# A change to a kernel

A Trainium2 kernel in raw Bass. Each change is traced through the code before it is run; then its result is given, and at the end why.

## The inputs

From the reference program:

~~~python
kernel_name = 'mk_recurrent_d1_jaxref_r4_699e76'
~~~

The reference program's inputs, by name, type and shape:

~~~text
L0_attn_x: float32 [4, 512, 512]
L0_attn_wq: float32 [2048, 512]
L0_attn_wk: float32 [512, 512]
L0_attn_wv: float32 [512, 512]
L0_attn_wo: float32 [512, 2048]
L0_ffn_gate_w: float32 [512, 1536]
L0_ffn_up_w: float32 [512, 1536]
L0_ffn_down_w: float32 [1536, 512]
L0_ffn_gate_scale: float32 [1536]
L0_ffn_up_scale: float32 [1536]
L0_ffn_down_scale: float32 [512]
~~~

## The kernel

This version passes the check below. Parts that the changes do not touch are left out, as marked.

~~~python
from contextlib import ExitStack
import concourse.bass as bass
from concourse import mybir
F32 = mybir.dt.float32
F32R = mybir.dt.float32r
BF16 = mybir.dt.bfloat16
I32 = mybir.dt.int32
ALU = mybir.AluOpType
ACT = mybir.ActivationFunctionType
P = 128
NB, S, D = 4, 512, 512
H, HKV, DH = 16, 4, 128
FF = 1536
EPS = 1e-5
KT = D // P
TT = S // P
MT = FF // P
NG = HKV
HG = H // HKV
PT = 1 + HG
ROT = DH // 2
HALF = S // 2
BLOCKS = [(2, 0, 2, 2, 2), (2, 2, 2, 2, 2), (3, 0, HG, 3, 1), (0, 0, HG, 1, 1), (1, 0, HG, 1, 1), (0, 0, HG, 0, 1)]
NBL = len(BLOCKS)
OTILES = [(slice(0, 2), slice(HALF, S)), (slice(2, 4), slice(HALF, S)),
          (slice(0, HG), slice(P, 2 * P)), (slice(0, HG), slice(0, P))]
ODONE = [2, 2, 4, 5]
OF_BLOCK = [0, 1, None, 2, 2, 3]
NOT = len(OTILES)
LAG = 3
VD = HALF // P
QD = HG // 2
SC = QD
NEL = SC + NBL
SRING = 5
HEAD = 3
RRING = 3
FLAG = 2
FRING = 3
PARTS = 3
XRING = 6
ORDER = [1, 2, 3, 0]
LGROUPS = [(0, 2), (2, 4), (4, 8), (8, 12), (12, 16)]
SLABS = 2
WRING = 3
WHOLE = PARTS * KT * P
GU = 2 * KT * P
PIECES = ([(m, c * KT * P, (c + 1) * KT * P) for c0, c1 in ((0, 2), (2, PARTS)) for m in range(SLABS) for c in range(c0, c1)]
          + [(m, 0, WHOLE) for m in range(SLABS, MT)])
NPIECES = len(PIECES)
UNITS = [(s, m) for m in range(MT) for s in (0, 1)] + [(s, m) for s in (2, 3) for m in range(MT)]
NU = len(UNITS)
UNIT = {sm: u for u, sm in enumerate(UNITS)}
TRING = 3
QK = 1 + HG
VT_AT = {(2, m): 2 * TT + m for m in range(TT)} | {(3, m): 3 * TT + m for m in range(TT)}
NV = NB * TT
VSLOT = 2
VFIRST = 4
SPILL = 4
LND = 4
DECAY_JOBS = [(2, 0), (2, 1), (0, 0), (0, 1), (1, 0), (1, 1), (3, 0), (3, 1)]
REFETCH = {2: 0, 3: 1, 4: 0, 5: 1}
VD_AT = {}
for x, t in enumerate((1, 3, 5, 7, 9, 11, 13, 15)):
    for half in range(2):
        VD_AT[2 + (t + half) // MT, (t + half) % MT] = (x, half)
AW_FROM = 6
WARM = 14
WARM_MORE = 4
EXP_MASK = 0x7F800000
F8_SCALE = 1.5 * 2.0**20
F8_FLOOR = 1.5 * 2.0**14
def attention_mlp_kernel(nc, x_nat, x_t, attn_w, wv_tab, out_w, mlp_w, scales, rope_tab, decay_tab, q_decay_tab,
                         k_decay_tab, ident_in, out):
    ctx = ExitStack()
    with ctx:
        sem = lambda name: ctx.enter_context(nc.semaphore(name))
        def sb(name, shape, dt=F32, scope=ctx):
            return scope.enter_context(nc.sbuf_tensor(name, shape, dt))
        v_dram = nc.dram_tensor("v_split", (NB, NG, P, 2, TT, DH), F32, kind="Internal").ap()
        vd_dram = nc.dram_tensor("v_decayed", (NB, NG, P, VD, 2, S), F32, kind="Internal").ap()
        xn_dram = nc.dram_tensor("xn_split", (NB, P, 2, KT, S), F32, kind="Internal").ap()
        g_dram = nc.dram_tensor("mlp_gate", (KT, P, NB * S), F32, kind="Internal").ap()
# ... lines 85 to 111 left out
        wv = sb("wv", [P, 2, KT, NG * DH], F32R, scope=mlp)
# ... lines 113 to 119 left out
        mv = sb("mv", [P, NB * TT, 2], scope=mlp)
# ... lines 121 to 123 left out
        rstd = sb("rstd", [P, NB * TT], scope=mlp)
        nmr = sb("nmr", [P, NB * TT], scope=mlp)
        mlp.close()
        wv_raw = f_all[:, MT - KT:MT, :]
# ... lines 128 to 145 left out
        bank = [ctx.enter_context(nc.psum_tensor(f"bank{i}", [P, 512], F32)) for i in range(8)]
# ... lines 147 to 153 left out
        def st_bank(n):
            return bank[7] if is_first(n) else bank[3]
        def o_bank(i, last):
            return bank[4] if last and i == NOT - 1 else o_ps[i]
        tail_ps = [bank[5], bank[0], bank[3], bank[1], bank[2], bank[6]]
        SHORT = 4
        ON_DVE = (3, 5)
        TAIL = [(0, slice(HALF, S)), (1, slice(HALF, S)), (2, slice(0, S)), (3, slice(0, S)), (0, slice(0, HALF)), (1, slice(0, HALF))]
        def tail_in(u):
            return tail_sb[:, :, u, :]
        def proj_bank(n, tile):
            return ([bank[4], bank[5], bank[6], bank[4], bank[5]] if is_first(n) else proj_ps)[tile]
        kt_ps = bank[7]
        def v_bank(v):
            return bank[4 + v] if v < TT else bank[v - TT] if v < 2 * TT else bank[7]
        def v_slot(v):
            return v_first[v % VFIRST // 2][:, v % 2] if v < 2 * TT else vs[:, v % VSLOT]
        def v_ring(v):
            return (v % VFIRST, v // VFIRST) if v < 2 * TT else (VFIRST + v % VSLOT, (v - 2 * TT) // VSLOT)
        def xn_of(s):
            return xn12[:, s - 1] if s in (1, 2) else xn0[:]
        x_in = [sem(f"x_in{i}") for i in range(XRING)]
# ... lines 176 to 179 left out
        aw_in = sem("aw_in"); ow_in = sem("ow_in"); gate_out = sem("gate_out"); xn_out = sem("xn_out"); xn_out0 = sem("xn_out0")
        fin_ld = [sem(f"fin_ld{u}") for u in range(KT)]
        stored = [sem(f"stored{u}") for u in range(KT)]
        tail_ld = [sem(f"tail_ld{u}") for u in range(KT)]; tail_stored = sem("tail_stored")
        warm_d = sem("warm_d")
        stats_d = sem("stats_d"); aggr_d = sem("aggr_d"); var_d = sem("var_d"); pow_c = sem("pow_c"); pow_d = sem("pow_d")
        floor_c = sem("floor_c"); newton = sem("newton"); rstd_d = sem("rstd_d")
        normed = sem("normed"); ln_t = sem("ln_t"); ln_hi = sem("ln_hi"); ln_lo = sem("ln_lo")
        k_exp = sem("k_exp"); k_made = sem("k_made"); k_neg = sem("k_neg"); w_ready = sem("w_ready")
        gu_done = sem("gu_done"); silu_d = sem("silu_d"); f_d = sem("f_d"); f_hi = sem("f_hi"); f_lo = sem("f_lo")
        down_d = sem("down_d"); gate_d = sem("gate_d")
        aw_hi = sem("aw_hi"); aw_lo = sem("aw_lo"); ow_hi = sem("ow_hi"); ow_lo = sem("ow_lo")
        proj_d = sem("proj_d"); turned = sem("turned"); rot_d = sem("rot_d"); qk_sum = sem("qk_sum")
        qk_hi = sem("qk_hi"); qk_lo = sem("qk_lo")
        wv_in = [sem(f"wv_in{k}") for k in range(KT)]; wv_hi = sem("wv_hi"); wv_lo = sem("wv_lo")
        v_d = sem("v_d"); v_hi = sem("v_hi"); v_lo = sem("v_lo")
# ... lines 196 to 207 left out
        def ln_ps(i):
            return bank[i % TT] if i < 2 * TT else bank[7]
        def ready(m, down=False):
            if m < SLABS:
                return 2 * SLABS + m + 1 if down else 2 * m + 2
            return PARTS * SLABS + 2 * (m - SLABS) + (2 if down else 1)
        def slot(e):
            return (e + VD) % SRING
        def prior(n, e):
            return n * NEL + (e - SRING + 1 if e >= SRING else e + SRING - NEL + 1 if e < NEL - SRING else e - NEL + 1)
        def run_steps(eng, step):
            def group(g, final):
                step(g * NB, g, 0, start=True, final=final)
                with eng.Fori(1, NB - 1) as b:
                    step(b + g * NB, g, b, final=final)
                step(g * NB + (NB - 1), g, NB - 1, edge=not final, final=final, last=final)
            group(0, False)
            with eng.Fori(1, NG - 1) as g:
                group(g, False)
            group(NG - 1, True)
        @block.sync
        def _(sp):
            def load_x(i):
                if i >= XRING:
                    sp.wait_ge(ln_t, i - XRING + 1)
                sp.dma_start(stage[:, i % XRING, :], x_nat[ORDER[i // TT], :, i % TT, :]).then_inc(x_in[i % XRING], 16)
            def load_piece(q):
                m, c0, c1 = PIECES[q]
                sp.dma_start(wst[:, m, c0:c1], mlp_w[m, :, c0:c1]).then_inc(w_first[q], 16)
            def load_w(m):
                if m >= WRING:
                    sp.wait_ge(w_ready, ready(m - WRING, down=True))
                sp.dma_start(wst[:, m % WRING, :], mlp_w[m]).then_inc(w_in[m % WRING], 16)
            def spill_xn(s):
                sp.wait_ge(ln_lo, TT * (s + 1))
                sp.dma_start(xn_dram[ORDER[s]], xn_of(s).bitcast(F32)).then_inc(xn_out0 if s == 0 else xn_out, 16)
            def spill_last(i):
                a, k = i // 2, i % 2 * 2
                sp.wait_ge(ln_lo, NB * TT)
                sp.dma_start(xn_dram[ORDER[NB - 1], :, a, k:k + 2, :], xn0[:, a, k:k + 2, :].bitcast(F32)).then_inc(xn_out, 16)
            def store_gates(s):
                for d in range(KT):
                    sp.wait_ge(gate_d, s * KT + d + 1)
                    sp.dma_start(g_dram[d, :, bass.ts(ORDER[s], S)], gout[:, d, :]).then_inc(gate_out, 16)
            def load_decay(g):
                sp.dma_start(decay[:], decay_tab[g]).then_inc(decay_in, 16)
                sp.dma_start(q_decay[:], q_decay_tab[g]).then_inc(decay_in, 16)
            def load_aw(g):
                sp.dma_start(stage[:, 0:PT, :], attn_w[g]).then_inc(aw_in, 16)
            def store_v(v):
                s, j = divmod(v, TT)
                sp.wait_ge(v_lo, v + 1)
                for part in range(2):
                    sp.dma_start(v_dram[ORDER[s], :, :, part, j, :].rearrange("g p e -> p g e"),
                                 v_slot(v)[:, part]).then_inc(v_out[v_ring(v)[0]], 16)
# ... lines 263 to 273 left out
            def store_vd(x, half):
                s, j = DECAY_JOBS[x]
                for g in (2 * half, 2 * half + 1):
                    y = NG * x + g
                    sp.wait_ge(vd_lo, y + 1)
                    sp.dma_start(vd_dram[ORDER[s], g, :, j], vd_split[:, y % 2].bitcast(F32)).then_inc(vd_out[y % 2], 16)
            for i in range(TT):
                load_x(i)
            sp.dma_start(ident[:], ident_in).then_inc(ident_sem, 16)
            for k in range(KT):
                sp.dma_start(wv_raw[:, k, :], wv_tab[:, k, :]).then_inc(wv_in[k], 16)
            for i in range(TT, 2 * TT):
                load_x(i)
            load_piece(0)
            load_piece(1)
            sp.dma_start(scale_sb[:], scales).then_inc(const_in, 16)
            sp.dma_start(k_decay[:], k_decay_tab).then_inc(k_decay_in, 16)
# ... lines 291 to 336 left out
            def load_v(b, g):
                sp.dma_start(v_r[:].bitcast(F32), v_dram[b, g]).then_inc(v_in, 16)
            def load_vd(b, g):
                sp.dma_start(vd_r[:].bitcast(F32), vd_dram[b, g]).then_inc(vd_in, 16)
# ... lines 341 to 344 left out
            def load_xn(n, b):
                sp.wait_ge(proj_d, n * PT + PT)
                sp.dma_start(xn0[:].bitcast(F32), xn_dram[b]).then_inc(xn_in, 16)
            def load_fin(b, u):
                if b >= 1:
                    sp.wait_ge(stored[u], 16 * b)
                sp.dma_start(fin[:, u, 0, :], x_t[u, :, bass.ts(b, S)]).then_inc(fin_ld[u], 16)
                sp.dma_start(fin[:, u, 1, :], g_dram[u, :, bass.ts(b, S)]).then_inc(fin_ld[u], 16)
            def store_fin(b, u):
                sp.wait_ge(fin_d, b * KT + u + 1)
                sp.dma_start(out[u, :, bass.ts(b, S)], fin[:, u, 0, :]).then_inc(stored[u], 16)
# ... lines 356 to 394 left out
            def load_tail(u):
                tokens = slice((NB - 1) * S, NB * S)
                if u == 0:
                    sp.wait_ge(proj_d, NG * NB * PT)
                sp.dma_start(tail_in(u)[:, 0, :], x_t[u, :, tokens]).then_inc(tail_ld[u], 16)
                sp.dma_start(tail_in(u)[:, 1, :], g_dram[u, :, tokens]).then_inc(tail_ld[u], 16)
            def last_stores():
                for k, (u, cols) in enumerate(TAIL):
                    if k in (2, 3):
                        store_fin(NB - 2, k)
                    sp.wait_ge(tail_d, k + 1)
                    sp.dma_start(out[u, :, (NB - 1) * S + cols.start:(NB - 1) * S + cols.stop],
                                 tail_in(u)[:, 0, cols]).then_inc(tail_stored, 16)
# ... lines 408 to 413 left out
            for u in range(KT):
                sp.wait_ge(stored[u], 16 * (NB - 1))
            sp.wait_ge(tail_stored, 16 * len(TAIL))
        @block.scalar
        def _(act):
            def norm(i):
                act.wait_ge(rstd_d, i // TT + 2)
                act.activation(stage[:, i % XRING, :], stage[:, i % XRING, :], ACT.Identity,
                               bias=nmr[:, i:i + 1], scale=rstd[:, i:i + 1]).then_inc(normed, 1)
            def norm_hi(i):
                s, j = divmod(i, TT)
                act.wait_ge(ln_t, i + 1)
                if i == 3 * TT:
                    act.wait_ge(xn_out0, 16)
                act.copy(xn_of(s)[:, 0, :, bass.ts(j, P)],
                         ln_ps(i)[:].rearrange("p (k c) -> p k c", k=KT)).then_inc(ln_hi, 1)
            def w_floor(q):
                m, c0, c1 = PIECES[q]
                act.wait_ge(k_exp, q + 1)
                act.activation(mag[:, c0:c1], mag[:, c0:c1], ACT.Relu, bias=floor_b[:],
                               scale=F8_SCALE).then_inc(k_made, 1)
            def silu_gate(s, m):
                u = UNIT[s, m]
# ... lines 437 to 443 left out
                dst = fz0[:, m % 2, :] if s == 0 else f_all[:, m, :]
                act.activation(dst, gu_ps[(2 * u) % 3][:], ACT.Silu, scale=scale_sb[:, m:m + 1]).then_inc(silu_d, 1)
            def fuse_hi(e):
                s, m = divmod(e, MT)
                act.wait_ge(f_d, UNIT[s, m] + 1)
                if e >= FRING:
                    act.wait_ge(down_d, e - FRING + 1)
                src = fz0[:, m % 2, :] if s == 0 else f_all[:, m, :]
                act.copy(fsplit[:, e % FRING, 0, :], src).then_inc(f_hi, 1)
            def gates(s, d0=0, d1=KT):
                act.wait_ge(down_d, s * MT + MT)
                if s >= 1:
                    act.wait_ge(gate_out, s * (16 * KT))
                for d in range(d0, d1):
                    act.activation(gout[:, d, :], down_ps[d][:], ACT.Silu,
                                   scale=scale_sb[:, 2 * MT + d:2 * MT + d + 1]).then_inc(gate_d, 1)
            def aw_split_hi(g, t):
                act.wait_ge(aw_in, g * 16 + 16)
                act.copy(aw[:, 0, t, :, :], stage[:, t, :]).then_inc(aw_hi, 1)
            def wv_split_hi(k):
                act.wait_ge(wv_in[k], 16)
                act.copy(wv[:, 0, k, :], wv_raw[:, k, :]).then_inc(wv_hi, 1)
            def v_round(v):
                act.wait_ge(v_d, v + 1)
                r, use = v_ring(v)
                if use >= 1:
                    act.wait_ge(v_out[r], 32 * use)
                if v == 2 * TT:
                    act.wait_ge(w_ready, ready(MT - 1, down=True))
                elif v in (2 * TT + 2, 2 * TT + 3):
                    act.wait_ge(raw_d, v - 2 * TT - 1)
                elif v >= 3 * TT:
                    act.wait_ge(raw_d, v - 3 * TT + 5)
                act.copy(v_slot(v)[:, 0].bitcast(F32R), v_bank(v)[:].rearrange("p (g e) -> p g e", g=NG)).then_inc(v_hi, 1)
            def vd_round(x, half):
                for g in (2 * half, 2 * half + 1):
                    y = NG * x + g
                    act.wait_ge(vd_m, y + 1)
                    if y >= 2:
                        act.wait_ge(vd_out[y % 2], 16 * (y // 2))
                    act.copy(vd_split[:, y % 2, 0, :], vd_sb[:, y % 2, :]).then_inc(vd_hi, 1)
            act.preload_act_table(ACT.Silu)
            wv_split_hi(0)
            norm_hi(0)
            for k in range(1, KT):
                wv_split_hi(k)
            for i in range(1, TT):
                norm_hi(i)
            for v in range(TT):
                v_round(v)
            for i in range(TT, 2 * TT):
                norm_hi(i)
            act.wait_ge(floor_c, 1)
            w_floor(0)
            w_floor(1)
            v_round(TT)
            v_round(TT + 1)
            w_floor(2)
            w_floor(3)
# ... lines 503 to 547 left out
            def ow_split_hi(g, h):
                act.wait_ge(ow_in, g * 16 + 16)
                if h == 0:
                    act.wait_ge(out_d, g * (NB * KT) + KT)
                act.copy(ow[:, 0, h, :], stage[:, h, :]).then_inc(ow_hi, 1)
            def qk_round(n, r):
                first = is_first(n)
                act.wait_ge(qk_sum, n * QK + r + 1)
                if not first:
                    act.wait_ge(score_d, n * NBL)
                dst = k_r[:, 0, :] if r == 0 else q_r[:, 0, r - 1, :]
                act.copy(dst, rot1[:, r % RRING, :]).then_inc(qk_hi, 1)
# ... lines 560 to 569 left out
            def kn_round(n):
                act.wait_ge(kt_d, n + 1)
                act.copy(kn_r[:, 0, :, :], kt_ps[:, 0:HALF].rearrange("p (t e) -> p t e", t=VD)).then_inc(kn_hi, 1)
            def st_round(n):
                act.wait_ge(state_d, n + 1)
                act.copy(st_r[:, 0, :, :], st_bank(n)[:].rearrange("p (h e) -> p h e", h=HG)).then_inc(st_hi, 1)
# ... lines 576 to 608 left out
            def o_round(n, i, last=False):
                act.wait_ge(d_used, n * NEL + SC + ODONE[i] + 1)
                if i == 0:
                    act.wait_ge(out_d, n * KT + KT)
                hs, qs = OTILES[i]
                act.copy(o_r[:, 0, hs, qs], o_bank(i, last)[:].rearrange("p (h c) -> p h c", h=hs.stop - hs.start)).then_inc(o_hi, 1)
# ... lines 615 to 655 left out
        def _(dve):
            def tile_stats(i):
                dve.wait_ge(x_in[i % XRING], 16 * (i // XRING + 1))
                dve.bn_stats(stats[:, i, :], stage[:, i % XRING, :]).then_inc(stats_d, 1)
            def mean_var(grp):
                i0, i1 = LGROUPS[grp]
                dve.wait_ge(stats_d, i1)
                for i in range(i0, i1):
                    dve.bn_aggr(mv[:, i, :], stats[:, i, :]).then_inc(aggr_d, 1)
                dve.wait_ge(aggr_d, i1)
                dve.tensor_scalar(rs[:, 0, i0:i1], mv[:, i0:i1, 1], EPS, None, ALU.add).then_inc(var_d, 1)
            def inv_std(grp):
                i0, i1 = LGROUPS[grp]
                c = 2 * grp + max(0, grp - 3)
                guess = rs[:, 1, i0:i1]
                dve.wait_ge(pow_d, grp + 1)
                dve.tensor_tensor(rs[:, 2, i0:i1], guess, rs[:, 0, i0:i1], ALU.mult).then_inc(newton, 1)
                dve.wait_ge(newton, c + 1)
                dve.scalar_tensor_tensor(out=rs[:, 3, i0:i1], in0=rs[:, 2, i0:i1], scalar=-0.5, in1=guess,
                                         op0=ALU.mult, op1=ALU.mult).then_inc(newton, 1)
                dve.wait_ge(newton, c + 2)
                done = rstd_d if i1 <= 2 * TT else newton
                dve.scalar_tensor_tensor(out=rstd[:, i0:i1], in0=rs[:, 3, i0:i1], scalar=1.5, in1=guess,
                                         op0=ALU.add, op1=ALU.mult).then_inc(done, 1)
                if i1 <= 2 * TT:
                    return
                dve.wait_ge(newton, c + 3)
                dve.scalar_tensor_tensor(out=nmr[:, i0:i1], in0=mv[:, i0:i1, 0], scalar=-1.0, in1=rstd[:, i0:i1],
                                         op0=ALU.mult, op1=ALU.mult).then_inc(rstd_d, 1)
            def norm(i):
                dve.wait_ge(rstd_d, 1 if i < LGROUPS[0][1] else 2 if i < LGROUPS[1][1] else 3)
                dve.tensor_scalar(stage[:, i % XRING, :], stage[:, i % XRING, :], mv[:, i, 0:1], rstd[:, i:i + 1],
                                  ALU.subtract, ALU.mult).then_inc(normed, 1)
            def norm_lo(i):
                s, j = divmod(i, TT)
                dve.wait_ge(ln_hi, i + 1)
                hi, lo = (xn_of(s)[:, part, :, bass.ts(j, P)] for part in range(2))
                dve.tensor_tensor(lo, ln_ps(i)[:].rearrange("p (k c) -> p k c", k=KT), hi.bitcast(F32),
                                  ALU.subtract).then_inc(ln_lo, 1)
            def w_exponent(q):
                m, c0, c1 = PIECES[q]
                if m < SLABS:
                    dve.wait_ge(w_first[q], 16)
                else:
                    dve.wait_ge(w_in[m % WRING], 16 * ((m - SLABS) // WRING + 1))
                if m >= SLABS:
                    dve.wait_ge(w_ready, ready(m - 1, down=True))
                elif m == 1:
                    dve.wait_ge(w_ready, ready(0, down=True) if c0 >= GU else c0 // (KT * P) + 1)
                dve.tensor_scalar(mag[:, c0:c1].bitcast(I32), wst[:, m % WRING, c0:c1].bitcast(I32),
                                  EXP_MASK, None, ALU.bitwise_and).then_inc(k_exp, 1)
            def w_round(q):
                m, c0, c1 = PIECES[q]
                dve.wait_ge(k_made, q + 1)
                dve.scalar_tensor_tensor(out=wst[:, m % WRING, c0:c1], in0=mag[:, c0:c1], scalar=F8_FLOOR,
                                         in1=wst[:, m % WRING, c0:c1], op0=ALU.add, op1=ALU.subtract).then_inc(k_neg, 1)
                dve.wait_ge(k_neg, q + 1)
                if c0 < GU:
                    top = min(c1, GU)
                    dve.scalar_tensor_tensor(out=gu_w[:, m].rearrange("p a k c -> p (a k c)")[:, c0:top],
                                             in0=mag[:, c0:top], scalar=F8_FLOOR, in1=wst[:, m % WRING, c0:top],
                                             op0=ALU.add, op1=ALU.subtract).then_inc(w_ready, 1)
                if c1 > GU:
                    dve.scalar_tensor_tensor(out=dn_w[:, m].rearrange("p k c -> p (k c)"), in0=mag[:, GU:c1], scalar=F8_FLOOR,
                                             in1=wst[:, m % WRING, GU:c1], op0=ALU.add, op1=ALU.subtract).then_inc(w_ready, 1)
            def fuse(s, m):
                u = UNIT[s, m]
                f = fz0[:, m % 2, :] if s == 0 else f_all[:, m, :]
                dve.wait_ge(gu_done, 2 * u + 2)
                dve.wait_ge(silu_d, u + 1)
                dve.scalar_tensor_tensor(out=f, in0=gu_ps[(2 * u + 1) % 3][:], scalar=scale_sb[:, MT + m:MT + m + 1],
                                         in1=f, op0=ALU.mult, op1=ALU.mult).then_inc(f_d, 1)
            def wv_split_lo(k):
                dve.wait_ge(wv_hi, k + 1)
                dve.tensor_tensor(wv[:, 1, k, :], wv_raw[:, k, :], wv[:, 0, k, :].bitcast(F32), ALU.subtract).then_inc(wv_lo, 1)
            def v_rest(v):
                dve.wait_ge(v_hi, v + 1)
                dve.tensor_tensor(v_slot(v)[:, 1].bitcast(F32R), v_bank(v)[:].rearrange("p (g e) -> p g e", g=NG),
                                  v_slot(v)[:, 0], ALU.subtract).then_inc(v_lo, 1)
            def vd_mult(x, half):
                s, j = DECAY_JOBS[x]
                if half == 0:
                    if x in REFETCH:
                        dve.wait_ge(v_back[x % VSLOT], 32 if x in (2, 3) else 64)
                    else:
                        dve.wait_ge(v_lo, s * TT + j + 1)
                    dve.tensor_tensor(v_raw[:, x % 2], vs[:, x % VSLOT, 0], vs[:, x % VSLOT, 1], ALU.add).then_inc(raw_d, 1)
                dve.wait_ge(raw_d, x + 1)
                for g in (2 * half, 2 * half + 1):
                    y = NG * x + g
                    if y >= 2:
                        dve.wait_ge(vd_lo, y - 1)
                    dve.tensor_tensor(vd_sb[:, g % 2, :].rearrange("p (h e) -> p h e", h=HG),
                                      v_raw[:, x % 2, g, :].unsqueeze(1).broadcast_to([P, HG, DH]),
                                      k_decay[:, g, j, :].unsqueeze(2).broadcast_to([P, HG, DH]), ALU.mult).then_inc(vd_m, 1)
            def vd_rest(x, half):
                for g in (2 * half, 2 * half + 1):
                    y = NG * x + g
                    dve.wait_ge(vd_hi, y + 1)
                    dve.tensor_tensor(vd_split[:, y % 2, 1, :], vd_sb[:, y % 2, :], vd_split[:, y % 2, 0, :].bitcast(F32),
                                      ALU.subtract).then_inc(vd_lo, 1)
            def aw_split_lo(g, t):
                dve.wait_ge(aw_hi, g * PT + t + 1)
                dve.tensor_tensor(aw[:, 1, t, :, :],
                                  stage[:, t, :].rearrange("p (k c) -> p k c", k=KT),
                                  aw[:, 0, t, :, :].bitcast(F32), ALU.subtract).then_inc(aw_lo, 1)
            dve.memset(acc[:, 0, 0, :], 0.0).then_inc(warm_d, 1)
            tile_stats(0)
            tile_stats(1)
            mean_var(0)
            tile_stats(2)
            inv_std(0)
            norm(0)
            norm(1)
            tile_stats(3)
            mean_var(1)
            norm_lo(0)
            inv_std(1)
            norm(2)
            norm(3)
            norm_lo(1)
            wv_split_lo(0)
            wv_split_lo(1)
            norm_lo(2)
            norm_lo(3)
            wv_split_lo(2)
            wv_split_lo(3)
            for i in range(TT, 2 * TT):
                tile_stats(i)
            mean_var(2)
            inv_std(2)
            for i in range(TT, 2 * TT):
                norm(i)
            v_rest(0)
            for i in range(TT, 2 * TT):
                norm_lo(i)
            w_exponent(0)
            w_exponent(1)
# ... lines 794 to 808 left out
            fuse(0, 0)
            w_exponent(5)
            w_round(5)
            w_exponent(6)
            fuse(1, 0)
            for m in range(1, MT):
                if m + 1 < MT:
                    w_round(PARTS * SLABS + m + 1 - SLABS)
                fuse(0, m)
                if m + 2 < MT:
                    w_exponent(PARTS * SLABS + m + 2 - SLABS)
                if m in (4, 5):
                    tile_stats(2 * TT + 2 * (m - 4))
                    tile_stats(2 * TT + 2 * (m - 4) + 1)
                if m == 5:
                    mean_var(3)
                if m == 6:
                    inv_std(3)
                if 7 <= m < 7 + TT:
                    norm_lo(2 * TT + m - 7)
                fuse(1, m)
            dve.wait_ge(k_decay_in, 16)
            for s in (2, 3):
                for m in range(MT):
                    if s == 2 and m < 2:
                        tile_stats(3 * TT + 2 * m)
                        tile_stats(3 * TT + 2 * m + 1)
                    if s == 2 and m == 1:
                        mean_var(4)
                    if s == 2 and m == 2:
                        inv_std(4)
                    if (s, m) in VD_AT:
                        vd_mult(*VD_AT[s, m])
                    fuse(s, m)
                    if (s, m) in VD_AT:
                        vd_rest(*VD_AT[s, m])
                    if (s, m) in VT_AT:
# ... lines 846 to 850 left out
            def ow_split_lo(g, h):
                dve.wait_ge(ow_hi, g * HG + h + 1)
                dve.tensor_tensor(ow[:, 1, h, :], stage[:, h, :], ow[:, 0, h, :].bitcast(F32),
                                  ALU.subtract).then_inc(ow_lo, 1)
# ... lines 855 to 870 left out
            def qk_rest(n, r):
                dve.wait_ge(qk_hi, n * QK + r + 1)
                dst, hi = (k_r[:, 1, :], k_r[:, 0, :]) if r == 0 else (q_r[:, 1, r - 1, :], q_r[:, 0, r - 1, :])
                dve.tensor_tensor(dst, rot1[:, r % RRING, :], hi.bitcast(F32), ALU.subtract).then_inc(qk_lo, 1)
            def q_decay_head(n, h):
                e = h // 2
                if h % 2 == 0:
                    if_later(n, lambda: dve.wait_ge(d_lo, prior(n, e)))
                dve.tensor_tensor(d_sb[:, slot(e), bass.ts(h % 2, HALF)], rot1[:, (h + 1) % RRING, HALF:S],
                                  q_decay[:, h, :], ALU.mult).then_inc(q_decayed, 1)
            def kn_rest(n):
                dve.wait_ge(kn_hi, n + 1)
                dve.tensor_tensor(kn_r[:, 1, :, :], kt_ps[:, 0:HALF].rearrange("p (t e) -> p t e", t=VD),
                                  kn_r[:, 0, :, :].bitcast(F32), ALU.subtract).then_inc(kn_lo, 1)
            def st_rest(n):
                dve.wait_ge(st_hi, n + 1)
                dve.tensor_tensor(st_r[:, 1, :, :], st_bank(n)[:].rearrange("p (h e) -> p h e", h=HG),
                                  st_r[:, 0, :, :].bitcast(F32), ALU.subtract).then_inc(st_lo, 1)
# ... lines 889 to 918 left out
            def o_rest(n, i, last=False):
                dve.wait_ge(o_hi, n * NOT + i + 1)
                hs, qs = OTILES[i]
                dve.tensor_tensor(o_r[:, 1, hs, qs], o_bank(i, last)[:].rearrange("p (h c) -> p h c", h=hs.stop - hs.start),
                                  o_r[:, 0, hs, qs].bitcast(F32), ALU.subtract).then_inc(o_lo, 1)
            def accumulate(n, g, b, u):
                dve.wait_ge(out_d, n * KT + KT + u + 1)
                if is_first(g):
                    dve.tensor_copy(acc[:, b, u, :], out_ps[u][:]).then_inc(acc_d, 1)
                    return
                dve.tensor_tensor(acc[:, b, u, :], out_ps[u][:], acc[:, b, u, :], ALU.add).then_inc(acc_d, 1)
            def finish(n, b, u):
                dve.wait_ge(acc_d, n * KT + KT + u + 1)
                dve.wait_ge(fin_ld[u], b * 32 + 32)
                dve.tensor_tensor(fin[:, u, 1, :], acc[:, b, u, :], fin[:, u, 1, :], ALU.mult).then_inc(fin_p, 1)
                dve.wait_ge(fin_p, b * KT + u + 1)
                dve.tensor_tensor(fin[:, u, 0, :], fin[:, u, 1, :], fin[:, u, 0, :], ALU.add).then_inc(fin_d, 1)
            def last_rest(n, e):
                dve.wait_ge(d_hi, n * NEL + e + 1)
                dve.tensor_tensor(d_r[:, slot(e), 1, :], d_sb[:, slot(e), :],
                                  d_r[:, slot(e), 0, :].bitcast(F32), ALU.subtract).then_inc(last_lo, 1)
            def short_piece(k):
                u, cols = TAIL[k]
                width = cols.stop - cols.start
                x, gate = tail_in(u)[:, 0, cols], tail_in(u)[:, 1, cols]
                dve.wait_ge(tail_out, k + 1)
                dve.wait_ge(pre_d, k - SHORT + 1)
                dve.tensor_tensor(gate, tail_ps[k][:, 0:width], gate, ALU.mult).then_inc(tail_p, 1)
                dve.wait_ge(tail_p, k + 1)
                dve.tensor_tensor(x, gate, x, ALU.add).then_inc(tail_d, 1)
# ... lines 949 to 961 left out
                def collect(u):
                    accumulate(n, g, b, u)
                    if final and u < KT - 2:
                        finish(n, b, u)
# ... lines 966 to 1014 left out
        def _(pool):
            pool.memset(floor_b[:], -F8_FLOOR).then_inc(floor_c, 1)
            pool.memset(minus_half[:], -0.5).then_inc(pow_c, 1)
            pool.wait_ge(pow_c, 1)
            def power(grp):
                i0, i1 = LGROUPS[grp]
                pool.wait_ge(var_d, grp + 1)
                pool.tensor_tensor(rs[:, 1, i0:i1], rs[:, 0, i0:i1], minus_half[:, 0:i1 - i0], ALU.pow).then_inc(pow_d, 1)
            def fuse_rest(e):
                s, m = divmod(e, MT)
                src = fz0[:, m % 2, :] if s == 0 else f_all[:, m, :]
                pool.wait_ge(f_hi, e + 1)
                pool.tensor_tensor(fsplit[:, e % FRING, 1, :], src, fsplit[:, e % FRING, 0, :].bitcast(F32),
                                   ALU.subtract).then_inc(f_lo, 1)
            power(0)
            power(1)
            power(2)
            for m in range(MT):
                fuse_rest(m)
                if m == 5:
                    power(3)
            fuse_rest(MT)
            for s in (2, 3):
                for m in range(MT):
                    fuse_rest((s - 1) * MT + m + 1)
                    if s == 2 and m == 1:
                        power(4)
            def decayed_rest(n, e):
                pool.wait_ge(d_hi, n * NEL + e + 1)
                pool.tensor_tensor(d_r[:, slot(e), 1, :], d_sb[:, slot(e), :],
                                   d_r[:, slot(e), 0, :].bitcast(F32), ALU.subtract).then_inc(d_lo, 1)
            def projections(n, beside={}):
                for r in range(QK):
# ... lines 1048 to 1056 left out
            def finish(n, b, u):
                pool.wait_ge(acc_d, n * KT + KT + u + 1)
                pool.wait_ge(fin_ld[u], b * 32 + 32)
                pool.tensor_tensor(fin[:, u, 1, :], acc[:, b, u, :], fin[:, u, 1, :], ALU.mult).then_inc(fin_p, 1)
                pool.wait_ge(fin_p, b * KT + u + 1)
                pool.tensor_tensor(fin[:, u, 0, :], fin[:, u, 1, :], fin[:, u, 0, :], ALU.add).then_inc(fin_d, 1)
            def ahead(k):
                u, cols = TAIL[k]
                x, gate = tail_in(u)[:, 0, cols], tail_in(u)[:, 1, cols]
                pool.wait_ge(tail_ld[u], 32)
                pool.tensor_tensor(acc[:, NB - 1, u, cols], acc[:, NB - 1, u, cols], gate, ALU.mult).then_inc(pre_p, 1)
                pool.wait_ge(pre_p, k - SHORT + 1)
                pool.tensor_tensor(x, acc[:, NB - 1, u, cols], x, ALU.add).then_inc(pre_d, 1)
# ... lines 1070 to 1093 left out
        def _(pe):
            def products(dst, pairs, start=True, stop=True):
                for x, (a, b) in enumerate(pairs):
                    last = pe.matmul(dst, a, b, start=start and x == 0, stop=stop and x == len(pairs) - 1)
                return last
            SPLIT = [(0, 0), (0, 1), (1, 0)]
            def v_part(v, parts, end=len(SPLIT) - 1):
                s, j = divmod(v, TT)
                for x in parts:
                    a, c = SPLIT[x]
                    last = products(v_bank(v)[:], [(xn_of(s)[:, a, k, bass.ts(j, P)], wv[:, c, k, :]) for k in range(KT)],
                                    start=x == 0, stop=x == end)
                return last
            def v_first_high(v):
                pe.wait_ge(ln_hi, v + 1)
                for k in range(KT):
                    if v == 0:
                        pe.wait_ge(wv_hi, k + 1)
                    pe.matmul(v_bank(v)[:], xn_of(0)[:, 0, k, bass.ts(v, P)], wv[:, 0, k, :], start=k == 0, stop=False)
            def v_first_low(v):
                pe.wait_ge(ln_lo, v + 1)
                v_part(v, (2,), end=1)
            def v_first_rest(v):
                if v == 0:
                    pe.wait_ge(wv_lo, KT)
                v_part(v, (1,), end=1).then_inc(v_d, 1)
            def warm_up(count):
                for _ in range(count):
                    pe.matmul(bank[7][:], acc[:, 0, 0, 0:P // 2].bitcast(BF16), acc[:, 0, 0, 0:S // 2].bitcast(BF16),
                              start=True, stop=True)
            def v_tile(v):
                if v < 2 * TT:
                    pe.wait_ge(ln_lo, v + 1)
                elif v in (2 * TT, 3 * TT):
                    pe.wait_ge(ln_lo, v + TT)
                else:
                    pe.wait_ge(v_lo, v)
                v_part(v, range(len(SPLIT))).then_inc(v_d, 1)
            def ln_transpose(i):
                pe.wait_ge(normed, i + 1)
                if TT <= i < 2 * TT:
                    pe.wait_ge(ln_lo, i - TT + 1)
                elif i in (2 * TT, 3 * TT):
                    pe.wait_ge(v_lo, i)
                elif i > 2 * TT:
                    pe.wait_ge(ln_lo, i)
                for k in range(KT):
                    last = pe.transpose(ln_ps(i)[:, bass.ts(k, P)], stage[:, i % XRING, bass.ts(k, P)], ident[:])
                last.then_inc(ln_t, 1)
            def free_bank(q):
                if q >= 3:
                    pe.wait_ge(f_d if (q - 3) % 2 else silu_d, (q - 3) // 2 + 1)
                else:
                    pe.wait_ge(v_lo, q + 1)
            def gate_up_half(u, side, part):
                s, m = UNITS[u]
                return products(gu_ps[(2 * u + side) % 3][:], [(gu_w[:, m, side, k, :], xn_of(s)[:, part, k, :]) for k in range(KT)],
                                start=(part == 0), stop=(part == 1))
            def gate_up(u):
                s, m = UNITS[u]
                for side in range(2):
                    if s == 0:
                        pe.wait_ge(w_ready, 2 * m + side + 1 if m < SLABS else ready(m))
                    elif m == 0:
                        pe.wait_ge(ln_lo, TT * (s + 1))
# ... lines 1159 to 1162 left out
            def down(e):
                s, m = divmod(e, MT)
                pe.wait_ge(f_lo, e + 1)
                if s == 0:
                    pe.wait_ge(w_ready, ready(m, down=True))
                if e == 0:
                    pe.wait_ge(v_lo, 2 * TT)
# ... lines 1170 to 1174 left out
                last.then_inc(down_d, 1)
            pe.wait_ge(warm_d, 1)
            warm_up(WARM)
            pe.wait_ge(ident_sem, 16)
            ln_transpose(0)
            ln_transpose(1)
            warm_up(WARM_MORE)
            v_first_high(0)
            v_first_high(1)
            ln_transpose(2)
            ln_transpose(3)
            v_first_low(0)
            v_first_low(1)
            v_first_high(2)
            v_first_high(3)
            v_first_low(2)
            v_first_low(3)
            for v in range(TT):
                v_first_rest(v)
            for i in range(TT, 2 * TT):
                ln_transpose(i)
            for v in range(TT, 2 * TT):
                v_tile(v)
            gate_up(UNIT[0, 0])
            gate_up(UNIT[1, 0])
# ... lines 1200 to 1237 left out
            def transpose_k(n):
                pe.wait_ge(qk_sum, n * QK + 1)
                if not is_first(n):
                    pe.wait_ge(o_lo, (n - 1) * NOT + 3)
                else:
                    pe.wait_ge(v_lo, NV)
                for j in range(VD):
                    last = pe.transpose(kt_ps[:, bass.ts(j, P)], rot1[:, 0, bass.ts(j, P)], ident[:])
                last.then_inc(kt_d, 1)
            def state(n):
                pe.wait_ge(kn_lo, n + 1)
                if_later(n, lambda: pe.wait_ge(o_lo, n * NOT))
                pe.wait_ge(vd_in, n * 16 + 16)
                for j in range(VD):
                    last = products(st_bank(n)[:], [(kn_r[:, a, j, :], vd_r[:, j, c, :]) for a, c in SPLIT],
                                    start=(j == 0), stop=(j == VD - 1))
                last.then_inc(state_d, 1)
# ... lines 1255 to 1267 left out
            def projections(n, g_edge=None, skip_first=1, beside={}):
                for tile in range(skip_first, PT):
                    project(n, tile, g_edge)
                    if tile == 2:
                        transpose_k(n)
                    for other in beside.get(tile, ()):
                        other()
# ... lines 1275 to 1308 left out
            def last_out_projection(n):
                pe.wait_ge(acc_d, n * KT + KT)
                for k, (u, cols) in enumerate(TAIL):
                    if k == 0:
                        pe.wait_ge(o_lo, n * NOT + 2)
                    elif k == 2:
                        pe.wait_ge(o_lo, n * NOT + NOT)
                    products(tail_ps[k][:, 0:cols.stop - cols.start], [(ow[:, a, h, bass.ts(u, P)], o_r[:, c, h, cols])
                                                                       for h in range(HG) for a, c in SPLIT]).then_inc(tail_out, 1)
            def out_projection(n, g, u):
                if u == 0:
                    pe.wait_ge(rot_d, n * QK + QK + 1)
                elif u == 2:
                    pe.wait_ge(rot_d, n * QK + QK + 2)
                elif u == KT - 1:
                    pe.wait_ge(acc_d, n * KT + KT + 1)
                products(out_ps[u][:], [(ow[:, a, h, bass.ts(u, P)], o_r[:, c, h, :])
                                        for h in range(HG) for a, c in SPLIT]).then_inc(out_d, 1)
# ... lines 1327 to 1342 left out
                def first_out():
                    pe.wait_ge(o_lo, n * NOT + NOT)
                    if start:
                        pe.wait_ge(ow_lo, g * HG + HG)
                    out_projection(n, g, 0)
# ... lines 1348 to 1375 left out
def is_first(n):
    return isinstance(n, int) and n == 0
def if_later(n, wait):
    if not is_first(n):
        wait()
# ... lines 1381 to 1396 left out
    return rope, c(decay), c(q_decay), c(k_decay), np.eye(P, dtype=f)
def kernel(L0_attn_x, L0_attn_wq, L0_attn_wk, L0_attn_wv, L0_attn_wo, L0_ffn_gate_w, L0_ffn_up_w, L0_ffn_down_w,
# ... lines 1399 to 1408 left out
    wv_tab = c(np.asarray(L0_attn_wv).reshape(NG * DH, KT, P).transpose(2, 1, 0))
# ... lines 1410 to 1420 left out
    args = [nc.dram_tensor(f"in_{k}", a.shape, F32, kind="ExternalInput").ap() for k, a in arrays.items()]
    out = nc.dram_tensor("out_t", (KT, P, NB * S), F32, kind="ExternalOutput").ap()
# ... lines 1423 to 1427 left out
~~~

## The check

Each version is built for the chip and then run in the instruction-level simulator with its race detector on. The run must end, and the outputs must be finite and agree with the reference within bounds. A version can fail by a data race, a semaphore race, a deadlock, NaN or inf, wrong values, a read of memory that it has not written, or a refusal by the build. The simulator fills memory that was never written with NaN and refuses most reads of bytes that still belong to an earlier tile.

## Change 1, to the kernel above

~~~diff
--- before.py
+++ after.py
@@ -40,7 +40,7 @@
 PARTS = 3
 XRING = 6
 ORDER = [1, 2, 3, 0]
-LGROUPS = [(0, 2), (2, 4), (4, 8), (8, 12), (12, 16)]
+LGROUPS = [(0, 1), (1, 2), (2, 4), (4, 8), (8, 12), (12, 16)]
 SLABS = 2
 WRING = 3
 WHOLE = PARTS * KT * P
@@ -67,7 +67,7 @@
         VD_AT[2 + (t + half) // MT, (t + half) % MT] = (x, half)
 AW_FROM = 6
 WARM = 14
-WARM_MORE = 4
+ON_ACT = 2 * TT - 1
 EXP_MASK = 0x7F800000
 F8_SCALE = 1.5 * 2.0**20
 F8_FLOOR = 1.5 * 2.0**14
@@ -183,7 +183,7 @@
         tail_ld = [sem(f"tail_ld{u}") for u in range(KT)]; tail_stored = sem("tail_stored")
         warm_d = sem("warm_d")
         stats_d = sem("stats_d"); aggr_d = sem("aggr_d"); var_d = sem("var_d"); pow_c = sem("pow_c"); pow_d = sem("pow_d")
-        floor_c = sem("floor_c"); newton = sem("newton"); rstd_d = sem("rstd_d")
+        floor_c = sem("floor_c"); newton = sem("newton"); nmr_d = sem("nmr_d"); rstd_d = sem("rstd_d")
         normed = sem("normed"); ln_t = sem("ln_t"); ln_hi = sem("ln_hi"); ln_lo = sem("ln_lo")
         k_exp = sem("k_exp"); k_made = sem("k_made"); k_neg = sem("k_neg"); w_ready = sem("w_ready")
         gu_done = sem("gu_done"); silu_d = sem("silu_d"); f_d = sem("f_d"); f_hi = sem("f_hi"); f_lo = sem("f_lo")
@@ -277,11 +277,17 @@
                     y = NG * x + g
                     sp.wait_ge(vd_lo, y + 1)
                     sp.dma_start(vd_dram[ORDER[s], g, :, j], vd_split[:, y % 2].bitcast(F32)).then_inc(vd_out[y % 2], 16)
-            for i in range(TT):
-                load_x(i)
+            def load_wv(k):
+                sp.dma_start(wv_raw[:, k, :], wv_tab[:, k, :]).then_inc(wv_in[k], 16)
+            load_x(0)
             sp.dma_start(ident[:], ident_in).then_inc(ident_sem, 16)
-            for k in range(KT):
-                sp.dma_start(wv_raw[:, k, :], wv_tab[:, k, :]).then_inc(wv_in[k], 16)
+            load_x(1)
+            load_wv(0)
+            load_wv(1)
+            load_wv(2)
+            load_x(2)
+            load_wv(3)
+            load_x(3)
             for i in range(TT, 2 * TT):
                 load_x(i)
             load_piece(0)
@@ -417,7 +423,10 @@
         @block.scalar
         def _(act):
             def norm(i):
-                act.wait_ge(rstd_d, i // TT + 2)
+                if i == ON_ACT:
+                    act.wait_ge(nmr_d, 1)
+                else:
+                    act.wait_ge(rstd_d, i // TT + 3)
                 act.activation(stage[:, i % XRING, :], stage[:, i % XRING, :], ACT.Identity,
                                bias=nmr[:, i:i + 1], scale=rstd[:, i:i + 1]).then_inc(normed, 1)
             def norm_hi(i):
@@ -484,15 +493,18 @@
                     act.copy(vd_split[:, y % 2, 0, :], vd_sb[:, y % 2, :]).then_inc(vd_hi, 1)
             act.preload_act_table(ACT.Silu)
             wv_split_hi(0)
+            wv_split_hi(1)
             norm_hi(0)
-            for k in range(1, KT):
-                wv_split_hi(k)
+            wv_split_hi(2)
+            wv_split_hi(3)
             for i in range(1, TT):
                 norm_hi(i)
-            for v in range(TT):
-                v_round(v)
+            norm(ON_ACT)
+            v_round(0)
             for i in range(TT, 2 * TT):
                 norm_hi(i)
+            for v in range(1, TT):
+                v_round(v)
             act.wait_ge(floor_c, 1)
             w_floor(0)
             w_floor(1)
@@ -666,7 +678,7 @@
                 dve.tensor_scalar(rs[:, 0, i0:i1], mv[:, i0:i1, 1], EPS, None, ALU.add).then_inc(var_d, 1)
             def inv_std(grp):
                 i0, i1 = LGROUPS[grp]
-                c = 2 * grp + max(0, grp - 3)
+                c = 2 * grp + max(0, grp - 4)
                 guess = rs[:, 1, i0:i1]
                 dve.wait_ge(pow_d, grp + 1)
                 dve.tensor_tensor(rs[:, 2, i0:i1], guess, rs[:, 0, i0:i1], ALU.mult).then_inc(newton, 1)
@@ -677,13 +689,17 @@
                 done = rstd_d if i1 <= 2 * TT else newton
                 dve.scalar_tensor_tensor(out=rstd[:, i0:i1], in0=rs[:, 3, i0:i1], scalar=1.5, in1=guess,
                                          op0=ALU.add, op1=ALU.mult).then_inc(done, 1)
+                if i0 <= ON_ACT < i1:
+                    dve.wait_ge(rstd_d, grp + 1)
+                    dve.scalar_tensor_tensor(out=nmr[:, ON_ACT:i1], in0=mv[:, ON_ACT:i1, 0], scalar=-1.0, in1=rstd[:, ON_ACT:i1],
+                                             op0=ALU.mult, op1=ALU.mult).then_inc(nmr_d, 1)
                 if i1 <= 2 * TT:
                     return
                 dve.wait_ge(newton, c + 3)
                 dve.scalar_tensor_tensor(out=nmr[:, i0:i1], in0=mv[:, i0:i1, 0], scalar=-1.0, in1=rstd[:, i0:i1],
                                          op0=ALU.mult, op1=ALU.mult).then_inc(rstd_d, 1)
             def norm(i):
-                dve.wait_ge(rstd_d, 1 if i < LGROUPS[0][1] else 2 if i < LGROUPS[1][1] else 3)
+                dve.wait_ge(rstd_d, [i0 <= i < i1 for i0, i1 in LGROUPS].index(True) + 1)
                 dve.tensor_scalar(stage[:, i % XRING, :], stage[:, i % XRING, :], mv[:, i, 0:1], rstd[:, i:i + 1],
                                   ALU.subtract, ALU.mult).then_inc(normed, 1)
             def norm_lo(i):
@@ -704,11 +720,13 @@
                     dve.wait_ge(w_ready, ready(0, down=True) if c0 >= GU else c0 // (KT * P) + 1)
                 dve.tensor_scalar(mag[:, c0:c1].bitcast(I32), wst[:, m % WRING, c0:c1].bitcast(I32),
                                   EXP_MASK, None, ALU.bitwise_and).then_inc(k_exp, 1)
-            def w_round(q):
+            def w_round(q, between=None):
                 m, c0, c1 = PIECES[q]
                 dve.wait_ge(k_made, q + 1)
                 dve.scalar_tensor_tensor(out=wst[:, m % WRING, c0:c1], in0=mag[:, c0:c1], scalar=F8_FLOOR,
                                          in1=wst[:, m % WRING, c0:c1], op0=ALU.add, op1=ALU.subtract).then_inc(k_neg, 1)
+                if between is not None:
+                    between()
                 dve.wait_ge(k_neg, q + 1)
                 if c0 < GU:
                     top = min(c1, GU)
@@ -761,30 +779,32 @@
                                   aw[:, 0, t, :, :].bitcast(F32), ALU.subtract).then_inc(aw_lo, 1)
             dve.memset(acc[:, 0, 0, :], 0.0).then_inc(warm_d, 1)
             tile_stats(0)
+            mean_var(0)
             tile_stats(1)
-            mean_var(0)
-            tile_stats(2)
+            mean_var(1)
             inv_std(0)
             norm(0)
+            inv_std(1)
             norm(1)
+            tile_stats(2)
+            norm_lo(0)
             tile_stats(3)
-            mean_var(1)
-            norm_lo(0)
-            inv_std(1)
+            mean_var(2)
+            norm_lo(1)
+            inv_std(2)
             norm(2)
             norm(3)
-            norm_lo(1)
             wv_split_lo(0)
-            wv_split_lo(1)
             norm_lo(2)
             norm_lo(3)
+            wv_split_lo(1)
+            for i in range(TT, 2 * TT):
+                tile_stats(i)
+            mean_var(3)
             wv_split_lo(2)
             wv_split_lo(3)
-            for i in range(TT, 2 * TT):
-                tile_stats(i)
-            mean_var(2)
-            inv_std(2)
-            for i in range(TT, 2 * TT):
+            inv_std(3)
+            for i in range(TT, ON_ACT):
                 norm(i)
             v_rest(0)
             for i in range(TT, 2 * TT):
@@ -812,18 +832,21 @@
             w_exponent(6)
             fuse(1, 0)
             for m in range(1, MT):
-                if m + 1 < MT:
+                if m == 1:
+                    w_round(PARTS * SLABS, between=lambda: fuse(0, 1))
+                elif m + 1 < MT:
                     w_round(PARTS * SLABS + m + 1 - SLABS)
-                fuse(0, m)
+                if m > 1:
+                    fuse(0, m)
                 if m + 2 < MT:
                     w_exponent(PARTS * SLABS + m + 2 - SLABS)
                 if m in (4, 5):
                     tile_stats(2 * TT + 2 * (m - 4))
                     tile_stats(2 * TT + 2 * (m - 4) + 1)
                 if m == 5:
-                    mean_var(3)
+                    mean_var(4)
                 if m == 6:
-                    inv_std(3)
+                    inv_std(4)
                 if 7 <= m < 7 + TT:
                     norm_lo(2 * TT + m - 7)
                 fuse(1, m)
@@ -834,9 +857,9 @@
                         tile_stats(3 * TT + 2 * m)
                         tile_stats(3 * TT + 2 * m + 1)
                     if s == 2 and m == 1:
-                        mean_var(4)
+                        mean_var(5)
                     if s == 2 and m == 2:
-                        inv_std(4)
+                        inv_std(5)
                     if (s, m) in VD_AT:
                         vd_mult(*VD_AT[s, m])
                     fuse(s, m)
@@ -1026,19 +1049,18 @@
                 pool.wait_ge(f_hi, e + 1)
                 pool.tensor_tensor(fsplit[:, e % FRING, 1, :], src, fsplit[:, e % FRING, 0, :].bitcast(F32),
                                    ALU.subtract).then_inc(f_lo, 1)
-            power(0)
-            power(1)
-            power(2)
+            for grp in range(4):
+                power(grp)
             for m in range(MT):
                 fuse_rest(m)
                 if m == 5:
-                    power(3)
+                    power(4)
             fuse_rest(MT)
             for s in (2, 3):
                 for m in range(MT):
                     fuse_rest((s - 1) * MT + m + 1)
                     if s == 2 and m == 1:
-                        power(4)
+                        power(5)
             def decayed_rest(n, e):
                 pool.wait_ge(d_hi, n * NEL + e + 1)
                 pool.tensor_tensor(d_r[:, slot(e), 1, :], d_sb[:, slot(e), :],
@@ -1113,10 +1135,12 @@
             def v_first_low(v):
                 pe.wait_ge(ln_lo, v + 1)
                 v_part(v, (2,), end=1)
-            def v_first_rest(v):
-                if v == 0:
-                    pe.wait_ge(wv_lo, KT)
-                v_part(v, (1,), end=1).then_inc(v_d, 1)
+            def v_first_rest(k):
+                pe.wait_ge(wv_lo, k + 1)
+                for v in range(TT):
+                    mm = pe.matmul(v_bank(v)[:], xn_of(0)[:, 0, k, bass.ts(v, P)], wv[:, 1, k, :], start=False, stop=k == KT - 1)
+                    if k == KT - 1:
+                        mm.then_inc(v_d, 1)
             def warm_up(count):
                 for _ in range(count):
                     pe.matmul(bank[7][:], acc[:, 0, 0, 0:P // 2].bitcast(BF16), acc[:, 0, 0, 0:S // 2].bitcast(BF16),
@@ -1178,19 +1202,18 @@
             pe.wait_ge(ident_sem, 16)
             ln_transpose(0)
             ln_transpose(1)
-            warm_up(WARM_MORE)
             v_first_high(0)
+            v_first_low(0)
             v_first_high(1)
+            v_first_low(1)
             ln_transpose(2)
             ln_transpose(3)
-            v_first_low(0)
-            v_first_low(1)
             v_first_high(2)
             v_first_high(3)
             v_first_low(2)
             v_first_low(3)
-            for v in range(TT):
-                v_first_rest(v)
+            for k in range(KT):
+                v_first_rest(k)
             for i in range(TT, 2 * TT):
                 ln_transpose(i)
             for v in range(TT, 2 * TT):
~~~

### Trace

1. Hunks in diff order.
 - `LGROUPS`: six groups, (0,1),(1,2),(2,4),(4,8),(8,12),(12,16); indices of `mv`, `rs`, `rstd`, `nmr`.
 - `WARM_MORE` removed, `ON_ACT` = 2*4-1 = 7 added.
 - New semaphore `nmr_d`.
 - SP: first loads reordered (`x`, `ident`, `wv`).
 - ACT `norm`: wait on `nmr_d` for tile 7, else `rstd_d` at i//TT+3.
 - ACT order: `wv_split_hi(1)` earlier, `norm(ON_ACT)` added, `v_round(1..3)` after `norm_hi(4..7)`.
 - DVE `inv_std`: newton base, extra `nmr` write; `norm`: wait by group index.
 - DVE `w_round`: `between` hook; DVE prologue reordered; `norm` only for 4..6.
 - DVE main loop: `fuse(0, 1)` inside `w_round(6)`; group numbers raised by one.
 - Pool: `power` 0..3 up front, then 4 and 5.
 - PE: `v_first_rest` goes by k over banks 4..7; order of the first products changed.

2. Group counts. `mean_var(grp)` waits `stats_d` at i1 and `aggr_d` at i1: 1, 2, 4, 8, 12, 16, and each follows the matching `tile_stats`. Pool `power(grp)` waits `var_d` at grp+1, with groups issued 0 to 5 on both sides. Is the newton base right? Groups 0 to 3 add two each, so bases are 0, 2, 4, 6. Group 4 has base 8 and adds three (9, 10, 11), matching `c + 3` = 11. Group 5 has base 10+1 = 11. Correct.

3. `rstd_d`. Groups 0 to 3 give 1 to 4; groups 4 and 5 increment on the `nmr` write, to 5 and 6. ACT `norm(8)` waits 8//4+3 = 5 and `norm(12)` waits 6. DVE `norm(0)`, `norm(1)`, `norm(2)`, `norm(4)` wait 1, 2, 3, 4. All agree.

4. Who writes `nmr[:, 7]`? `inv_std(3)` has `4 <= 7 < 8`, waits `rstd_d` at 4, and writes `nmr[:, ON_ACT:i1]` = column 7, incrementing `nmr_d`. ACT waits `nmr_d` at 1, which also covers `rstd[:, 7]`. The stage slot is 7 % 6 = 1; `load_x(7)` waits `ln_t` at 2, and `tile_stats(7)` waited `x_in[1]` at 32 before `nmr_d` could rise. The operands of `norm(7)` are ordered.

5. Who counts `normed` now? `ln_transpose(i)` has `pe.wait_ge(normed, i + 1)`. DVE increments for 0, 1, 2, 3, then 4, 5, 6; ACT increments for 7. Before the change DVE did all of 0..7, and ACT's `norm(8)` waited for a later `rstd_d` issued after them. Does anything put ACT's `norm(7)` after DVE's `norm(4)`? ACT waits only `nmr_d` at 1, preceded by `norm_hi(1..3)` with `ln_t` up to 4. DVE's order is `inv_std(3)` (which raises `nmr_d`), then `for i in range(TT, ON_ACT): norm(i)`. So `nmr_d` fires before `norm(4)`, `norm(5)` and `norm(6)` run, and the ACT tile runs beside them.

6. With real values: after `norm(3)` `normed` is 4. ACT's `norm(7)` may make it 5, or DVE's `norm(4)` may. PE at `ln_transpose(4)` waits for 5, so either increment meets it. If ACT comes first, PE may read `stage[:, 4, :]` while DVE still has to write it. The second wait, `ln_lo` at i-TT+1 = 1, says nothing of tile 4. The waits for 6 and 7 have the same flaw; only the wait for 8 needs all of them.

7. Could other PE waits before `ln_transpose(4)` close this? PE first waits `wv_lo` up to 4 in `v_first_rest`. On DVE `wv_split_lo(3)` stands before `inv_std(3)`, so that edge lies before `norm(4)`. No printed PE wait has an edge from DVE's `norm(4)`. In time DVE would usually finish `norm(4)` first (a 512-element fp32 single-source op against an ACTIVATE with two pointer operands), but that is timing and no order. The Trainium skill's architecture page states that engines run in parallel and synchronise only by semaphores.

8. Deadlock in the prologue? ACT `norm_hi(0)` needs `ln_t` 1. DVE `norm_lo(0)` and `norm_lo(1)` need `ln_hi` 1 and 2, which need transposes 0 and 1. PE `v_first_low(1)` needs `ln_lo` 2, issued on DVE before `norm(2)`, and transposes 2 and 3 come after it. `norm_lo(2)` needs `ln_hi` 3 from transpose 2, which needs `norm(2)`, earlier on DVE. `norm(7)` on ACT blocks until `inv_std(3)`; DVE needs up to there only `ln_hi` 4 and `wv_hi` 4, both issued earlier on ACT. `v_rest(0)` needs `v_round(0)`, after `norm(7)`, and `v_d` 1 after `wv_lo` 4. `norm_hi(4..7)` need transposes 4..7, which need no `v_hi`. No cycle.

9. `v_first_rest(k)`: banks 4..7 each were started by `v_first_high` with `start=k == 0`; `v_first_low` passes x=2, so neither start nor stop; the rest uses `start=False` and stops at k=3. Groups in separate banks do not disturb each other. `v_d` rises v = 0..3 at k=3. `v_round` order 0, then 1..3, keeps `v_hi` in step with v.

10. `w_round(6, between=fuse(0, 1))`: u = 2, so waits `gu_done` 6 and `silu_d` 3. `gate_up` for (0,1) needs `w_ready` 3 and 4, from pieces of m=1, before this. Parts of `gate_up` and `silu_gate` are left out; no printed line makes them need `w_ready` of piece 6. `k_neg` is still waited for after the hook. No printed cycle.

11. SP order: each `wv_in[k]` and `x_in` keeps its own semaphore, so reordering mixes no counts. The removed `warm_up(WARM_MORE)` only wrote bank 7, which `v_first_high(3)` starts afresh.

12. Weighing: counts, new reads and cycles hold. The single fault is `normed`, incremented from DVE and ACT without an order between them, while PE waits on intermediate values 5 to 7. The structure has this on every schedule; the wrong read itself depends on timing. The forecast is a semaphore race at `pe.wait_ge(normed, i + 1)` for tile 4, with the data race on the stage slot as its consequence.

Verdict before the run: it fails with a semaphore race (chance of passing: 15 in 100).

### Result

The version failed with a semaphore race.

~~~text
SemaphoreRace: PE (I-4754) waits for semaphore $149 normed >= 5, which can be met by DVE (I-2223) (incremented it to 5) and also by Activation (I-556) (incremented it to 8): on hardware the wait may pass after either.
~~~

## Trying a fix

Step 6 found this fault: PE's `normed` >= 5 for tile 4 is reachable by DVE's `norm(4)` or by Activation's unordered `norm(7)`. The 8 is Activation's position when counted last. Tile 7 needs its own signal; `nmr_d` can carry it without making Activation wait for DVE.

~~~diff
--- before.py
+++ after.py
@@ -429,5 +429,5 @@
                     act.wait_ge(rstd_d, i // TT + 3)
                 act.activation(stage[:, i % XRING, :], stage[:, i % XRING, :], ACT.Identity,
-                               bias=nmr[:, i:i + 1], scale=rstd[:, i:i + 1]).then_inc(normed, 1)
+                               bias=nmr[:, i:i + 1], scale=rstd[:, i:i + 1]).then_inc(nmr_d if i == ON_ACT else normed, 1)
             def norm_hi(i):
                 s, j = divmod(i, TT)
@@ -1155,5 +1155,8 @@
                 v_part(v, range(len(SPLIT))).then_inc(v_d, 1)
             def ln_transpose(i):
-                pe.wait_ge(normed, i + 1)
+                if i == ON_ACT:
+                    pe.wait_ge(nmr_d, 2)
+                else:
+                    pe.wait_ge(normed, i + 1 if i < ON_ACT else i)
                 if TT <= i < 2 * TT:
                     pe.wait_ge(ln_lo, i - TT + 1)
~~~

DVE alone now brings `normed` to 7, and Activation's `norm(8)` follows through `rstd_d` >= 5, making it 8. `nmr_d` rises to 1 on DVE and to 2 on Activation after its wait for 1, so PE's wait for 2 is ordered. Later waits drop by one. The risk is a left-out wait on `normed` that expects the old total, or a second fault hidden in the left-out `gate_up` lines; both seem unlikely. Chance of passing: 87 in 100.

The patched version passed the check.

The pass confirms that the shared `normed` count was the fault: tile 7 is now signalled on `nmr_d`, and the waits for tiles 4 to 6 count DVE's increments alone. The patch cures it without added order, and ACT's `norm(7)` may still run beside DVE's three. The doubts over left-out `normed` waits and `gate_up` brought no failure. The patched version was not run on a chip.

## Why change 1 failed

The rule, that a wait must not be one that either of two unordered increments can meet, comes from the message. An increment from a second engine is safe when it is ordered after the wait or after the increments that the wait counted; ACT's was ordered after neither.

Before the change, DVE made the first eight increments in program order. ACT's first came with `norm(8)`, which waited for `rstd_d` at 4, raised by an `inv_std(3)` that DVE issued after all eight.

A chip could be harmed (not run): if ACT came first, PE could transpose `stage[:, 4, :]` before DVE had normalised it. The message says the wait may pass after either on hardware, and the Trainium skill's architecture page calls unsynchronised access a real hazard.

The trace in hindsight. Steps 5 and 6 decided it, and the result names just that pair. One claim is false: step 8 says DVE needs "only `ln_hi` 4 and `wv_hi` 4" to get through `inv_std(3)`. It also waits there for `pow_d` 4 from Pool and for `x_in` up to tile 7, where `load_x(7)` in turn waits `ln_t` 2; the absence of a cycle still holds. Step 10 leans on `gate_up` and `silu_gate`, which are partly left out. The patched version keeps the prologue reorder and the `between` hook, and it passed, which settles the doubts of steps 8 to 10 for the simulator.

To carry over. When one iteration of a counted stage moves to another engine but keeps the shared semaphore, check for each intermediate wait whether the moved increment can arrive ahead of the increments that the wait stands for.
